# A change to a kernel

A Trainium2 kernel in raw Bass. Each change is traced through the code before it is run; then its result is given, and at the end why.

## The inputs

The reference program's inputs, by name, type and shape:

~~~text
x: float32 [64, 32, 256]
ctx_1024: float32 [64, 257, 256]
mask_Bx1xSxS2_bf0: bool [64, 1, 32, 257]
L0_xattn_q_w: float32 [256, 256]
L0_xattn_q_b: float32 [256]
L0_xattn_k_w: float32 [256, 256]
L0_xattn_k_b: float32 [256]
L0_xattn_v_w: float32 [256, 256]
L0_xattn_v_b: float32 [256]
L0_xattn_o_w: float32 [256, 256]
L0_xattn_o_b: float32 [256]
L0_attn_Wq: float32 [256, 256]
L0_attn_bq: float32 [256]
L0_attn_Wk: float32 [256, 256]
L0_attn_bk: float32 [256]
L0_attn_Wv: float32 [256, 256]
L0_attn_bv: float32 [256]
L0_attn_Wo: float32 [256, 256]
L0_attn_bo: float32 [256]
L0_ffn_weight: float8_e4m3fn [256, 256]
L0_ffn_weight_scale: float32 []
L0_ffn_bias: float32 [256]
L1_xattn_w_q: float32 [256, 256]
L1_xattn_b_q: float32 [256]
L1_xattn_w_k: float32 [256, 256]
L1_xattn_b_k: float32 [256]
L1_xattn_w_v: float32 [256, 256]
L1_xattn_b_v: float32 [256]
L1_xattn_w_o: float32 [256, 256]
L1_xattn_b_o: float32 [256]
L1_attn_gate_w1: float32 [256, 64]
L1_attn_gate_b1: float32 [64]
L1_attn_gate_w2: float32 [64, 32]
L1_attn_gate_b2: float32 [32]
L1_attn_U_w: float32 [256, 32]
L1_attn_V_w: float32 [256, 32]
L1_attn_conv_w: float32 [256, 3]
L1_attn_out_w: float32 [32, 256]
L1_attn_out_b: float32 [256]
L1_ffn_router_w: float32 [256, 8]
L1_ffn_router_b: float32 [8]
L1_ffn_sw1: float32 [256, 512]
L1_ffn_sb1: float32 [512]
L1_ffn_sw2: float32 [512, 256]
L1_ffn_sb2: float32 [256]
L1_ffn_rw1: float32 [8, 256, 512]
L1_ffn_rb1: float32 [8, 512]
L1_ffn_rw2: float32 [8, 512, 256]
L1_ffn_rb2: float32 [8, 256]
~~~

## The kernel

This version passes the check below. Parts that the changes do not touch are left out, as marked.

~~~python
from contextlib import ExitStack
import numpy as np
import concourse.bass as bass
from concourse import mybir
F32 = mybir.dt.float32
F32R = mybir.dt.float32r
BF16 = mybir.dt.bfloat16
I32 = mybir.dt.int32
U8 = mybir.dt.uint8
FP8 = mybir.dt.float8e4
ALU = mybir.AluOpType
ACT = mybir.ActivationFunctionType
AX = mybir.AxisListType
B, S, D = 64, 32, 256
SK = 257
SP = SK + SK % 2
P = 128
NT = B * S // P
BT = P // S
H, DH = 16, 16
G = H // BT
DO = DH + 1
L = BT
LAST = 32
KC = D // P
U = 4
R, GH = 32, 64
E, HID = 8, 512
HM = HID // P
TG = 4
TOP = 2
SLOTS = (TOP * B * S + E * (P - 1)) // P
# ... lines 33 to 36 left out
def build(nc, a):
    with ExitStack() as ctx:
        def sb(name, shape, dt=F32):
# ... lines 40 to 43 left out
        def x1_sb(name, shape, dt=F32):
# ... lines 45 to 48 left out
        psum = ctx.enter_context(nc.psum_tensor("psum", [P, 8, 512], F32))
        x = sb("x", [P, NT, D])
        ln_rstd = sb("ln_rstd", [P, NT])
        ident = sb("ident", [P, P])
# ... lines 53 to 64 left out
        def hold(eng, semaphore, count):
            if eng not in passed:
                passed[eng] = sem(f"passed_{len(passed)}")
            eng.wait_ge(semaphore, count)
            eng.sem_inc(passed[eng], 1)
# ... lines 70 to 82 left out
        def pool_rstd(pool, stats, count, g):
# ... lines 84 to 88 left out
            own = slice(g * U, (g + 1) * U)
# ... lines 90 to 143 left out
        def small_tensor(pe):
# ... lines 145 to 149 left out
            def step(n, live):
# ... lines 151 to 181 left out
                if live(0):
                    t, u = n(0)
                    c = layer(t)
                    kv = sm_cT if c.cross else sm_xT
# ... lines 186 to 199 left out
                    nc.tensor.matmul(psum[:, QK + t % 2, :], bias_pick[:], c.b_parts[:], start=False, stop=True,
                                     skip_group_check=True).then_inc(sm["qk_done"], 1)
                if live(0):
                    t, u = n(0)
                    c = layer(t)
                    kv = sm_cT if c.cross else sm_xT
# ... lines 206 to 281 left out
        def small_vector(dve):
            def bias(c):
# ... lines 284 to 288 left out
            def step(n, live):
# ... lines 290 to 360 left out
                if live(2):
                    t, u = n(2)
                    dve.wait_ge(sm["exp_ready"], t + 1)
                    if t >= U:
                        dve.wait_ge(sm["pv_done"], t - U + 1)
                    nc.vector.transpose(sm_pT[:, u, :], sm_p[:, u, :]).then_inc(sm["pT_ready"], 1)
# ... lines 367 to 374 left out
        def pool_bias(pool, norm_ready, x_biased, bias_ready, b_o):
            pool.wait_ge(bias_ready, 1)
            with pool.Fori(0, NT) as t:
                pool.wait_ge(norm_ready, t + 1)
                nc.gpsimd.tensor_tensor(x[:, t, :], x[:, t, :], b_o, ALU.add).then_inc(x_biased, 1)
        def small_bias(eng, c):
            def split(ins):
                ins.then_inc(sm["bias_split"], 1)
                split.count += 1
                eng.wait_ge(sm["bias_split"], split.count)
            split.count = 6 * smalls.index(c)
            low = slice(2 * S, P)
            eng.wait_ge(c.qk_bias_loaded, 16)
# ... lines 388 to 393 left out
        def small_pool(pool):
            for g in range(NT // U):
                pool_rstd(pool, x_stats, U * (g + 1), g)
                if g == 0:
                    pool.wait_ge(consts_loaded, 16 * 5)
                    nc.gpsimd.tensor_copy(bias_pick[:], bias_rows[:].broadcast_to([P, P])).then_inc(consts_cast, 1)
                    nc.gpsimd.tensor_copy(ident_b[:], ident[:]).then_inc(consts_cast, 1)
                    nc.gpsimd.tensor_copy(causal_b[:], causal[:]).then_inc(consts_cast, 1)
            for t in range(len(smalls) * NT):
# ... lines 403 to 406 left out
                nc.gpsimd.tensor_tensor(x[:, r, :], x[:, r, :], c.b_o[:], ALU.add).then_inc(sm["x_biased"], 1)
# ... lines 408 to 414 left out
                if t == 23:
                    pool.wait_ge(x1["last_high"], 1)
                    nc.gpsimd.tensor_tensor(x1_cls[1][:], x1_cl[:], x1_cls[0][:].bitcast(F32), ALU.subtract).then_inc(x1["last_split"], 1)
# ... lines 418 to 448 left out
        def ffn_magic(dve, i):
            for u in range(U):
                if i > 0:
                    dve.wait_ge(f8["q_ready"], U * (i - 1) + u + 1)
# ... lines 453 to 459 left out
        def ffn_outputs(dve, i):
            dve.wait_ge(f8["total_ready"], i + 1)
            for u in range(U):
                t = U * i + u
                dve.wait_ge(f8["out_done"], U * i + 2 * (u // 2 + 1))
                dve.wait_ge(f8["x_biased"], t + 1)
# ... lines 466 to 469 left out
        def ffn_vector(dve):
# ... lines 471 to 473 left out
            for i in range(ROUNDS):
# ... lines 475 to 479 left out
                for u in range(U):
                    dve.wait_ge(f8["added"], U * i + u + 1)
                    nc.vector.tensor_tensor(f8_q[:, u, :], f8_xn[:, i % 2, u, :], f8_magic[:, u, :], ALU.subtract).then_inc(f8["q_ready"], 1)
            x1_context(dve, 0, 0)
            ffn_outputs(dve, ROUNDS - 1)
        def ffn_pool(pool):
            pool.wait_ge(f8["w_ready"], 1)
            pool_rstd(pool, sm["stats_ready"], NT + 3 * U, 2)
            for i in range(ROUNDS):
# ... lines 489 to 494 left out
                for u in range(U):
                    t = U * i + u
                    pool.wait_ge(f8["norm_ready"], t + 1)
                    nc.gpsimd.tensor_tensor(x[:, t, :], x[:, t, :], f8_bias[:], ALU.add).then_inc(f8["x_biased"], 1)
# ... lines 499 to 502 left out
        def ffn_tensor(pe, i):
            pe.wait_ge(f8["w_ready"], 1)
            for v in range(PAIRS):
                pe.wait_ge(f8["q_ready"], U * i + 2 * v + 2)
# ... lines 507 to 513 left out
            for v in range(PAIRS):
# ... lines 515 to 517 left out
                for u in range(2 * v, 2 * v + 2):
                    for k in range(KC):
                        mm = nc.tensor.matmul(fed(u), f8_qT[:, u, k, :], f8_w[:, k, :], start=(k == 0), stop=(k == KC - 1),
                                              skip_group_check=True)
# ... lines 522 to 528 left out
        def ffn_scalar(act):
            def scale(i):
                act.wait_ge(f8["inv_ready"], i + 1)
                for u in range(U):
                    v = f8_xn[:, i % 2, u, :]
                    nc.scalar.activation(v, v, ACT.Identity, scale=f8_inv[:, u:u + 1]).then_inc(f8["scaled"], 1)
# ... lines 535 to 537 left out
            for i in range(ROUNDS):
                if i + 1 < ROUNDS:
                    scale(i + 1)
                for v in range(PAIRS):
# ... lines 542 to 544 left out
                    nc.scalar.activation(f8_qT[:, 2 * v:2 * v + 2, :, :].rearrange("p u k s -> p (u k s)"),
                                         psum[:, v, :].bitcast(BF16)[:, 0:2 * D], ACT.Copy).then_inc(f8["qT_ready"], 2)
# ... lines 547 to 564 left out
        x1_bk = x1_sb("x1_bk", [P, KC])
        x1_bv = x1_sb("x1_bv", [P, KC, P])
        x1_bo = x1_sb("x1_bo", [P, D])
        x1_ctx = x1_sb("x1_ctx", [P, KC, BT * SP])
        x1_cl = x1_sb("x1_cl", [P, KC, NT * LAST])
        x1_cls = [x1_sb(f"x1_cl{n}", [P, KC, NT * LAST], F32R) for n in ("h", "l")]
        x1_vl = x1_sb("x1_vl", [P, NT // U, D])
        x1_mask8 = x1_sb("x1_mask8", [P, BT * SK], U8)
        x1_wks = [x1_sb(f"x1_wk{n}", [P, KC, D], F32R) for n in ("h", "l")]
        x1_wvs = [x1_sb(f"x1_wv{n}", [P, KC, D], F32R) for n in ("h", "l")]
        row_pick = x1_sb("row_pick", [P, D])
        half_scale = x1_sb("half_scale", [P, 2])
# ... lines 577 to 584 stand in the diff
            pe.wait_ge(x1["weights_loaded"], 16 * 9)
            pe.wait_ge(sm["o_ready"], len(smalls) * NT)
            for k in range(KC):
                mm = nc.tensor.matmul(psum[:, 6, 0:D], x1_bv[:, k, :], x1_wo[:, k, :], start=(k == 0), stop=(k == KC - 1))
# ... lines 589 to 591 left out
        def x1_last_values(pe):
            pe.wait_ge(x1["last_split"], 1)
            pe.wait_ge(x1["w_split"], 4)
            for g in range(NT // U):
# ... lines 596 to 598 left out
                mm.then_inc(x1["vl_done"], 1)
        def x1_last_scalar(act):
            for v in range(PAIRS):
                act.wait_ge(x1["vl_done"], 2 * (v + 1))
                nc.scalar.activation(x1_vl[:, 2 * v:2 * v + 2, :].rearrange("p g c -> p (g c)"), psum[:, 4 + v, :],
                                     ACT.Copy).then_inc(x1["vl_ready"], 2)
        def queries_tensor(pe, i):
            if i == 0:
                pe.wait_ge(x1["vl_ready"], NT // U)
# ... lines 608 to 619 left out
            for m in range(KC):
                if i > 0:
                    pe.wait_ge(x1["q_ready"], KC * (i - 1) + m + 1)
# ... lines 623 to 634 left out
        def queries_scalar(act, i):
            if i > 0:
                act.wait_ge(x1["q_done"], KC * i)
            for v in range(PAIRS):
                act.wait_ge(x1["xT_done"], PAIRS * i + v + 1)
                nc.scalar.activation(x1_xT[:, :, v * 2 * P:(v + 1) * 2 * P].rearrange("p k (u s) -> p k u s", u=2),
                                     psum[:, 4 + v, :].rearrange("p (u k s) -> p k u s", u=2, k=KC), ACT.Copy).then_inc(x1["xT_ready"], 1)
            for m in range(KC):
                act.wait_ge(x1["q_done"], KC * i + m + 1)
                nc.scalar.activation(x1_qT[:, m, i * U * P:(i + 1) * U * P], psum[:, 6 + m, :], ACT.Identity,
                                     bias=x1_bq[:, m:m + 1]).then_inc(x1["q_ready"], 1)
        def context_high(act, t, par, k):
            act.wait_ge(x1["ctx_loaded"], 16 * (t + 1))
            nc.scalar.activation(x1_cs[par][0][:, k, :], x1_ctx[:, k, :], ACT.Copy).then_inc(x1["ctx_high"], 1)
# ... lines 649 to 674 stand in the diff
                    tile(t, t % 2, t > 0, t < NT, t < NT - 1)
                return
            tile(0, 0, False, True, True)
            with eng.Fori(0, (NT - 2) // 2) as i:
# ... lines 679 to 682 left out
        def exact(out, pairs, first, last, **kw):
            for n, (v, w) in enumerate(pairs):
                mm = nc.tensor.matmul(out, v, w, start=(first and n == 0), stop=(last and n == len(pairs) - 1), **kw)
            return mm
        def parts(v, w):
# ... lines 688 to 736 stand in the diff
                    pe.wait_ge(x1["max_ready"], J * t + G * b)
                for m in range(KC):
                    for rg in range(G):
                        rows = slice(32 * rg, 32 * rg + 32)
# ... lines 741 to 775 stand in the diff
                    mm = nc.tensor.matmul(psum[S * j:S * (j + 1), 7, 0:D], x1_plT[rows, j * S:(j + 1) * S], x1_vlbd[rows, (t - 1) // U, j, :],
                                          start=False, stop=True, skip_group_check=True)
# ... lines 778 to 805 stand in the diff
                    mix_turn(pe, 0)
                tile(t, *rest)
# ... lines 808 to 848 stand in the diff
                        if b == 0:
                            dve.wait_ge(x1["mask_ready"], 1 + t + 1)
                        hold(dve, x1["scores_done"], BT * t + b + 1)
                        for rg in range(G):
                            n = column(b, rg)
                            if before or b > 0:
                                hold(dve, x1["exp_ready"], J * t + G * (b - 1) + rg + 1)
                            nc.vector.tensor_tensor_reduce(out=x1_s[:, rg, :], in0=psum[:, 2 + rg, 0:SK], in1=x1_mask[par][:, b, :], scale=1.0,
                                                           scalar=-2 * MASKED, op0=ALU.add, op1=ALU.min,
                                                           accum_out=x1_nmax[:, par, n:n + 1]).then_inc(x1["max_ready"], 1)
                    if b == 0 and before:
                        dve.wait_ge(x1["exp_ready"], J * t)
                        nmax, rinv = x1_nmax[:, 1 - par, :], x1_rinv[:]
                        nc.vector.tensor_scalar(x1_void[:], nmax, 1e10, 0.0, ALU.mult, ALU.mult)
# ... lines 863 to 896 stand in the diff
            dve.wait_ge(x1["stats_ready"], NT)
        def x1_pool_weights(pool):
            pool.wait_ge(x1["weights_loaded"], 16 * 9)
            for w, (high, low) in ((x1_wk, x1_wks), (x1_wv, x1_wvs)):
# ... lines 901 to 903 left out
        def x1_context(eng, t, par):
            high, low = x1_cs[par]
            eng.wait_ge(x1["ctx_high"], KC * (t + 1))
            eng.tensor_tensor(low[:], x1_ctx[:], high[:].bitcast(F32), ALU.subtract).then_inc(x1["ctx_split"], 1)
        def x1_queries(pool, t, par):
            if isinstance(t, int) and t == 0:
                pool.wait_ge(tables_loaded, 16 * 3)
                pool.wait_ge(x1["q_ready"], KC)
            for half in range(2):
                for m in range(KC):
                    ins = nc.gpsimd.tensor_tensor(x1_qs[:, par, m, :, half * S:(half + 1) * S],
                                                  x1_qT[:, m, bass.ds(t * P, P)].rearrange("p (b s) -> p b s", s=S),
                                                  half_scale[:, half:half + 1].unsqueeze(2).broadcast_to([P, BT, S]), ALU.mult)
            ins.then_inc(x1["q_spread"], 1)
        def last_rows(pool):
            pool.wait_ge(x1["vl_ready"], NT // U)
            shape = [P, 2, BT, 2 * DH]
            for g in range(NT // U):
# ... lines 922 to 928 stand in the diff
            pool.wait_ge(x1["bias_ready"], 1)
            pool.wait_ge(x1["norm_ready"], NT)
            pool.wait_ge(x1["q_ready"], KC * NT // U)
            def tile(t, par, before, own, after):
                if after:
                    if before:
                        pool.wait_ge(x1["scores_done"], BT * t + 1)
                    x1_context(pool, t + 1, 1 - par)
                    x1_queries(pool, t + 1, 1 - par)
                if own:
                    row = x[:, bass.ds(t, 1), :].rearrange("p o c -> p (o c)")
                    nc.gpsimd.tensor_tensor(row, row, x1_bo[:], ALU.add).then_inc(x1["x_biased"], 1)
# ... lines 941 to 961 left out
        def mix_vector(dve):
# ... lines 963 to 966 left out
            def convolve(i):
                dve.wait_ge(mx["xT_ready"], U * (i + 1))
                for n, (j, to, source) in enumerate(((0, slice(1, S), slice(0, S - 1)), (2, slice(0, S - 1), slice(1, S)))):
                    for k in range(KC):
                        if n > 0:
                            dve.wait_ge(mx["conv_part"], KC * i + k + 1)
                        rows = lambda v: v[i % 2][:, k, :].rearrange("p (b s) -> p b s", s=S)
# ... lines 974 to 1007 left out
        def mix_tensor(pe):
            pe.wait_ge(mx["weights_loaded"], 16 * 7)
            pe.wait_ge(mx["one_ready"], 2)
            for i in range(ROUNDS):
# ... lines 1012 to 1035 left out
                for v in range(PAIRS):
                    for n in range(2):
                        u = 2 * v + n
                        mm = nc.tensor.matmul(mixed(v)[:, n * D:(n + 1) * D], mx_glob[:, u * P:(u + 1) * P], mx_wo[:], start=False, stop=True,
                                              skip_group_check=True)
                    mm.then_inc(mx["out_done"], 2)
        def mix_normalise(act, i):
            group_ready(act, "mix1", i)
            for u in range(U):
                t = U * i + u
                nc.scalar.activation(sm_xn[:, u, :], x[:, t, :], ACT.Identity, bias=ln_shift[:, t:t + 1],
                                     scale=ln_rstd[:, t:t + 1]).then_inc(mx["norm_ready"], 1)
        def mix_scalar(act):
            nc.scalar.preload_act_table(ACT.Sigmoid)
            act.wait_ge(mx["weights_loaded"], 16 * 7)
            def take(i):
                if i > 1:
                    act.wait_ge(mx["y_ready"], KC * (i - 1))
                for v in range(PAIRS):
                    act.wait_ge(mx["xT_done"], U * i + 2 * v + 2)
                    source = turned(v).rearrange("p (u k s) -> p k u s", u=2, k=KC)
                    own = slice(v * 2 * P, (v + 1) * 2 * P)
                    nc.scalar.activation(mx_xT[i % 2][:, :, own].rearrange("p k (u s) -> p k u s", u=2), source, ACT.Copy)
                    for k in range(KC):
                        ins = nc.scalar.activation(mx_y[i % 2][:, k, own].rearrange("p (u s) -> p u s", u=2), source[:, k], ACT.Copy,
# ... lines 1061 to 1064 left out
            for i in range(ROUNDS):
                act.wait_ge(mx["huv_done"], i + 1)
                nc.scalar.activation(mx_h[:], psum[0:GH, 1, :], ACT.Relu, bias=mx_b1[:, 0:1]).then_inc(mx["h_ready"], 1)
# ... lines 1068 to 1070 left out
                nc.scalar.activation(mx_gate[on_u, :], psum[on_u, 3, :], ACT.Sigmoid, bias=mx_b2[on_u, 0:1]).then_inc(mx["gate_ready"], 1)
# ... lines 1072 to 1077 left out
        def back_pool(pool):
            pool_rstd(pool, x1["stats_ready"], NT, ROUNDS - 1)
            for g in range(NG):
# ... lines 1081 to 1083 left out
                for u in range(U):
                    t = U * g + u
                    ready(pool, "norm_ready", t + 1)
                    nc.gpsimd.tensor_tensor(x[:, t, :], x[:, t, :], me_b2[:], ALU.add).then_inc(me["x_biased"], 1)
# ... lines 1088 to 1100 left out
        def ready(eng, name, n):
            eng.wait_ge(me[name], (NT if name in used or name in later else 2 * NT if name in early else 0) + n)
# ... lines 1103 to 1105 left out
        me_rows = nc.dram_tensor("moe1_rows", (NT * P, D), F32).ap()
# ... lines 1107 to 1142 left out
        def moe_take(act, g, v):
            n = PAIRS * g + v
            ready(act, "xT_done", n + 1)
            nc.scalar.activation(me_xT[:, :, n * 2 * P:(n + 1) * 2 * P].rearrange("p k (u s) -> p k u s", u=2),
                                 turned_tokens().rearrange("p (u k s) -> p k u s", u=2, k=KC),
                                 ACT.Copy).then_inc(me["xT_ready"], 1)
        def moe_exp(act):
            nc.scalar.preload_act_table(ACT.Exp)
            act.wait_ge(me["logits_read"], 1)
            nc.scalar.activation(me_pr[:], me_pr[:], ACT.Exp).then_inc(me["exp_ready"], 1)
        def moe_gates(dve):
# ... lines 1154 to 1157 left out
            nc.vector.tensor_tensor(me_pr[:], me_pr[:], me_st[:].unsqueeze(2).broadcast_to(wide), ALU.subtract).then_inc(me["logits_read"], 1)
            dve.wait_ge(me["exp_ready"], 1)
# ... lines 1160 to 1175 left out
        def moe_slots(dve):
            ready(dve, "counted", 1)
            wide = [P, E, NT]
            before, count = (counts(k).rearrange("p (e t) -> p e t", e=E) for k in range(2))
# ... lines 1180 to 1197 left out
            place = [P, TOP * NT, SLOTS]
            nc.vector.tensor_tensor(me_at, me_high[:].unsqueeze(2).broadcast_to(place),
                                    me_first[:].unsqueeze(1).broadcast_to(place), ALU.is_equal).then_inc(me["high_ready"], 1)
# ... lines 1201 to 1212 left out
        def tokens_here(c):
            here = [P, NT, P]
            n = slice(c * NT, (c + 1) * NT)
            nc.vector.tensor_tensor(me_here[:, n, :], me_low[:, n].unsqueeze(2).broadcast_to(here),
                              me_lane[:].unsqueeze(1).broadcast_to(here), ALU.is_equal).then_inc(me["here_ready"], 1)
        def moe_list(dve):
            ready(dve, "listed", 1)
            row, tile = (psum[:, 7, v * SLOTS:(v + 1) * SLOTS] for v in range(2))
# ... lines 1221 to 1226 left out
            nc.vector.tensor_scalar(me_token[:], me_goal[:], B * S - 1, None, ALU.bitwise_and).then_inc(me["list_ready"], 1)
# ... lines 1228 to 1320 left out
        def down_high(act, part):
# ... lines 1322 to 1324 left out
            for e in W2_ORDER[part * E // 2:(part + 1) * E // 2]:
                nc.scalar.activation(me_w2h[:, e, :], me_w[:, e, 1, :], ACT.Copy).then_inc(me["w2_high"], 1)
# ... lines 1327 to 1334 left out
        def slot_tensor(pe):
# ... lines 1336 to 1339 left out
            def turn(i):
                pe.wait_ge(row_loaded[i % SB], 16 * (i // SB + 1))
                if i >= 2:
                    ready(pe, "sT_ready", i - 1)
                for k in range(KC):
                    mm = nc.tensor.transpose(psum[:, 4 + i % 2, k * P:(k + 1) * P], me_row[:, i % SB, k * P:(k + 1) * P], ident[:])
                mm.then_inc(me["sT_done"], 1)
            turn(0)
            e = expert_of(pe, 0)
            for i in range(SLOTS + 1):
# ... lines 1350 to 1361 left out
                if i > 0:
# ... lines 1363 to 1367 left out
                    for m in range(HM):
                        cols = slice(m * D, (m + 1) * D)
# ... lines 1370 to 1374 left out
                own = e
                if i + 1 < SLOTS:
                    e = expert_of(pe, i + 1)
        def slot_scalar(act):
            def turn(i):
                ready(act, "sT_done", i + 1)
                if i >= 2:
                    ready(act, "s_up_done", i - 1)
                nc.scalar.activation(me_sT[:, i % 2].rearrange("p k s -> p (k s)"), psum[:, 4 + i % 2, 0:D], ACT.Copy).then_inc(me["sT_ready"], 1)
# ... lines 1384 to 1386 left out
            for i in range(SLOTS):
# ... lines 1388 to 1393 left out
                for m in range(HM):
                    ins = nc.scalar.activation(me_hT[:, i % 2, m, :], psum[:, i % 2, m * P:(m + 1) * P], ACT.Gelu,
                                               bias=me_eb1[:, bass.ds(e, 1), m:m + 1].rearrange("p e m -> p (e m)"))
# ... lines 1397 to 1400 left out
                nc.scalar.activation(me_hTh[:, i % 2], me_hT[:, i % 2], ACT.Copy).then_inc(me["s_h_high"], 1)
        def slot_vector(dve):
# ... lines 1403 to 1405 left out
            def up_weights(i):
# ... lines 1407 to 1409 left out
                nc.vector.tensor_copy(me_up[i % 2], me_w[:, bass.ds(e, 1), 0, :].rearrange("p e c -> p (e c)")).then_inc(me["up_w_ready"], 1)
# ... lines 1411 to 1436 left out
        def moe_pool(pool):
            ready(pool, "list_ready", 1)
            pool.wait_ge(me["rows_written"], 16 * NG)
            def gather(i):
                if i >= SB:
                    ready(pool, "sT_done", i - SB + 1)
                nc.gpsimd.indirect_dma_start(me_row[:, i % SB, :], None, me_rows,
                                             bass.IndirectOffsetOnAxis(me_token[:, i:i + 1], 0)).then_inc(row_loaded[i % SB], 16)
# ... lines 1445 to 1452 left out
        def moe_sync(sp):
# ... lines 1454 to 1464 left out
            rows = me_rows.rearrange("(t p) c -> p t c", p=P)
            for gr in range(NG):
                ready(sp, "norm_ready", TG * (gr + 1))
                sp.dma_start(rows[:, TG * gr:TG * (gr + 1), :], me_xn[:, TG * gr:TG * (gr + 1), :]).then_inc(me["rows_written"], 16)
# ... lines 1469 to 1482 left out
        with Scratch() as scratch:
# ... lines 1484 to 1514 left out
            sm_pT = scratch("sm_pT", [P, U, H * S])
            sm_o = scratch("sm_o", [P, U, D])
            sm_oT = scratch("sm_oT", [P, U, KC, P])
        with Scratch() as scratch:
            x1_p = scratch("x1_p", [P, J, SK])
            x1_k = scratch("x1_k", [P, 2, KC, SP])
            x1_s = scratch("x1_s", [P, G, SK])
            x1_xT = scratch("x1_xT", [P, KC, U * P])
            x1_qT = scratch("x1_qT", [P, KC, NT * P])
# ... lines 1524 to 1539 stand in the diff
            mx_gate = scratch("mx_gate", [GH + R, U * P])
            mx_sum = scratch("mx_sum", [GH + R, U * P])
            mx_gu = scratch("mx_gu", [GH + R, U * P])
            mx_glob = scratch("mx_glob", [GH + R, U * P])
        x1_weights.close()
# ... lines 1545 to 1719 left out
        def _(pool):
            pool.sem_inc(x1["mask_ready"], 1)
# ... lines 1722 to 1731 left out
def layout(inputs):
    f = {k: np.asarray(v) for k, v in inputs.items()}
    out = {}
    rows = lambda w: np.ascontiguousarray(w.reshape(KC, P, -1).transpose(1, 0, 2))
# ... lines 1736 to 1748 left out
    for name, q, k, v, o, perm in (
# ... lines 1750 to 1757 left out
        out[f"{name}_w_qkv"] = rows(np.concatenate([w[0][:, perm], w[1][:, perm], w[2]], axis=1))
        out[f"{name}_w_o"] = rows(w[3])
        out[f"{name}_b_qk"] = wide(np.concatenate([b[0][perm], b[1][perm]]))
        out[f"{name}_b_v"] = np.ascontiguousarray(np.broadcast_to(b[2].reshape(KC, P).T[:, :, None], (P, KC, P)))
        out[f"{name}_b_o"] = wide(b[3])
    out["ffn0_w"] = rows(f["L0_ffn_weight"].view(np.uint8).T).reshape(P, KC * D)
    out["ffn0_ws"] = np.ascontiguousarray(np.broadcast_to(f["L0_ffn_weight_scale"].reshape(1, 1), (P, 1)))
    out["ffn0_bias"] = wide(f["L0_ffn_bias"])
    by_lane = np.array([P * m + 32 * rg + DH * half + d for m in range(2) for half in range(2) for rg in range(G) for d in range(DH)])
# ... lines 1767 to 1773 stand in the diff
    out["xattn1_bv"] = np.ascontiguousarray(np.broadcast_to(f["L1_xattn_b_v"][by_pair].T[:, :, None], (P, KC, P)))
    out["xattn1_bo"] = wide(f["L1_xattn_b_o"])
    out["mix1_w"] = rows(np.concatenate([f["L1_attn_gate_w1"], f["L1_attn_U_w"], f["L1_attn_V_w"]], axis=1))
    out["mix1_b1"] = f["L1_attn_gate_b1"].reshape(GH, 1)
    out["mix1_w2"] = f["L1_attn_gate_w2"]
    out["mix1_b2"] = f["L1_attn_gate_b2"].reshape(R, 1)
    out["mix1_conv"] = rows(f["L1_attn_conv_w"])
    out["mix1_wo"] = np.concatenate([f["L1_attn_out_b"][None], np.zeros((GH - 1, D), np.float32), f["L1_attn_out_w"]])
    w1 = np.concatenate([f["L1_ffn_rw1"], f["L1_ffn_sw1"][None]]).reshape(E + 1, KC, P, HID).transpose(0, 2, 1, 3)
    w2 = np.concatenate([f["L1_ffn_rw2"], f["L1_ffn_sw2"][None]]).reshape(E + 1, HM, P, D).transpose(0, 2, 1, 3)
# ... lines 1784 to 1809 left out
    one = np.repeat(np.eye(BT * G, dtype=np.float32), DH, axis=1)
# ... lines 1811 to 1826 left out
~~~

## The check

Each version is built for the chip and then run in the instruction-level simulator with its race detector on. The run must end, and the outputs must be finite and agree with the reference within bounds. A version can fail by a data race, a semaphore race, a deadlock, NaN or inf, wrong values, a read of memory that it has not written, or a refusal by the build. The simulator fills memory that was never written with NaN and refuses most reads of bytes that still belong to an earlier tile.

## Change 1, to the kernel above

~~~diff
--- before.py
+++ after.py
@@ -577,8 +577,8 @@
         x1 = {s: sem(f"xattn1_{s}") for s in (
             "weights_loaded", "bias_product", "bias_ready", "norm_ready", "xT_done", "xT_ready", "q_done", "q_ready",
             "w_split", "ctx_loaded", "ctx_high", "ctx_split", "mask_loaded", "mask_ready",
-            "q_spread", "kv0_done", "kv1_done", "kv0_free", "kv1_free", "scores_done",
-            "max_ready", "exp_ready", "pT_done", "pT_ready", "pv_done", "last_done", "vlbd_ready", "rinv_ready", "last_high", "last_split", "vl_done", "vl_ready",
+            "q_spread", "k0_done", "k1_done", "k0_free", "k1_free", "vT_done", "vT_free", "scores_done",
+            "max_ready", "exp_ready", "pT_ready", "pv_done", "last_done", "vlbd_ready", "rinv_ready", "last_high", "last_split", "vl_done", "vl_ready",
             "heads_ready", "oT_ready", "x_biased", "stats_ready")}
         J = BT * G
         def x1_bias_product(pe):
@@ -649,26 +649,25 @@
         def mask(act, t, par):
             act.wait_ge(x1["mask_loaded"], 16 * (t + 1))
             nc.scalar.activation(x1_mask[par][:].rearrange("p b s -> p (b s)"), x1_mask8[:], ACT.Copy, scale=-MASKED).then_inc(x1["mask_ready"], 1)
-        PIECES = [("plT", 0, -1), ("k0", 1, 0), ("k1", 1, 0), ("v", 1, 0),
-                  ("k0", 2, 0), ("k1", 2, 0), ("v", 2, 0), ("out", 0, -1),
-                  ("k0", 3, 0), ("k1", 3, 0), ("v", 3, 0),
-                  ("k0", 0, 1), ("k1", 0, 1), ("v", 0, 1)]
-        LEAD = 11
+        PIECES = [("plT", 0, -1), ("k0", 1, 0), ("k1", 1, 0), ("k0", 2, 0), ("k1", 2, 0), ("out", 0, -1),
+                  ("k0", 3, 0), ("k1", 3, 0), ("k0", 0, 1), ("k1", 0, 1)]
+        LEAD = 8
         CB = BT // 2
+        KB = SK // S
         def column(b, rg):
             return (rg // CB) * 2 * BT + b * CB + rg % CB
-        def kv_bank(n):
+        def k_bank(n):
             return psum[:, n % 2, :]
         def place(kind, b=0):
             return next(n for n, (k, bb, _) in enumerate(PIECES) if (k, bb) == (kind, b))
-        def kv_count(n, t):
+        def k_count(n, t):
             return len(PIECES) // 2 * (t + 1) + n // 2 - (LEAD // 2 - 1)
-        def kv_free(eng, n, t):
-            eng.wait_ge(x1[f"kv{n % 2}_free"], kv_count(n, t))
-        def kv_done(eng, n, t):
-            eng.wait_ge(x1[f"kv{n % 2}_done"], kv_count(n, t))
-        def kv_taken(eng, n, t):
-            eng.wait_ge(x1[f"kv{n % 2}_free"], kv_count(n, t) + 1)
+        def k_free(eng, n, t):
+            eng.wait_ge(x1[f"k{n % 2}_free"], k_count(n, t))
+        def k_done(eng, n, t):
+            eng.wait_ge(x1[f"k{n % 2}_done"], k_count(n, t))
+        def k_taken(eng, n, t):
+            eng.wait_ge(x1[f"k{n % 2}_free"], k_count(n, t) + 1)
         def x1_tiles(eng, tile):
             if eng in (nc.tensor, nc.gpsimd):
                 for t in range(NT + 1):
@@ -688,49 +687,53 @@
             return ((v[0], w[0]), (v[0], w[1]), (v[1], w[0]))
         def x1_first_pieces(pe):
             pe.wait_ge(x1["w_split"], 4)
-            for k in ((LEAD - 1) % 2, 0, 1):
-                pe.sem_inc(x1[f"kv{k}_free"], 1)
-            pe.sem_inc(x1[f"kv{(LEAD - 1) % 2}_done"], 1)
+            for k in range(2):
+                pe.sem_inc(x1[f"k{k}_free"], 1)
             for n in range(LEAD, len(PIECES)):
                 x1_piece(pe, n, -1, 1, True)
         def x1_piece(pe, n, t, par, there):
             kind, b, whose = PIECES[n]
-            kv_free(pe, n, t)
-            if kind == "none" or not there:
-                pe.sem_inc(x1[f"kv{n % 2}_done"], 1)
-                pe.sem_inc(x1[f"kv{n % 2}_free"], 1)
+            k_free(pe, n, t)
+            if not there:
+                pe.sem_inc(x1[f"k{n % 2}_done"], 1)
+                pe.sem_inc(x1[f"k{n % 2}_free"], 1)
                 return
-            ct = x1_cs[(par + 1) % 2 if whose == 1 else par]
-            out = kv_bank(n)
-            if kind == "k0" and b == 0:
-                pe.wait_ge(x1["ctx_split"], t + 1 + 1)
+            out = k_bank(n)
             if kind in ("k0", "k1"):
+                ct = x1_cs[(par + 1) % 2 if whose == 1 else par]
+                if kind == "k0" and b == 0:
+                    pe.wait_ge(x1["ctx_split"], t + 1 + 1)
                 m = slice(int(kind[1]) * P, int(kind[1]) * P + P)
                 for k in range(KC):
                     mm = exact(out[:, 0:SP], parts([w[:, k, m] for w in x1_wks], [c[:, k, b * SP:(b + 1) * SP] for c in ct]),
                                k == 0, k == KC - 1)
-            elif kind == "v":
-                for c0 in range(2):
-                    cols = slice(b * SP + c0 * P, b * SP + (c0 + 1) * P)
-                    for k in range(KC):
-                        mm = exact(out[:, c0 * D:(c0 + 1) * D], parts([c[:, k, cols] for c in ct], [w[:, k, :] for w in x1_wvs]),
-                                   k == 0, k == KC - 1, skip_group_check=True)
             elif kind == "plT":
+                pe.wait_ge(x1["exp_ready"], J * t)
                 low = LAST * ((t - 1) % U)
                 mm = nc.tensor.matmul(out[low:low + J, 0:P], x1_p[:, :, SK - 1], ident[:], start=True, stop=True, skip_group_check=True)
             elif kind == "out":
-                pe.wait_ge(x1["oT_ready"], t + 1 + whose)
+                pe.wait_ge(x1["oT_ready"], t)
                 for k in range(KC):
                     mm = nc.tensor.matmul(out[:, 0:D], x1_oT[:, k * P:(k + 1) * P], x1_wo[:, k, :],
                                           start=(k == 0), stop=(k == KC - 1))
-            mm.then_inc(x1[f"kv{n % 2}_done"], 1)
+            mm.then_inc(x1[f"k{n % 2}_done"], 1)
+        def x1_values_turned(pe, n, ct):
+            b = n % BT
+            if n > 0:
+                pe.wait_ge(x1["vT_free"], n)
+            for m in range(KC):
+                for k in range(KC):
+                    mm = exact(psum[:, 6, m * D:(m + 1) * D], parts([w[:, k, m * P:(m + 1) * P] for w in x1_wvs],
+                                                                   [c[:, k, b * SP:b * SP + D] for c in ct]),
+                               k == 0, k == KC - 1, skip_group_check=True)
+            mm.then_inc(x1["vT_done"], 1)
         def x1_tensor(pe):
             pe.wait_ge(f8["x_updated"], NT)
             def piece(n, t, par, there):
                 x1_piece(pe, n, t, par, there)
             def scores(t, par, b):
                 for m in range(KC):
-                    kv_taken(pe, place(f"k{m}", b), t - (b == 0))
+                    k_taken(pe, place(f"k{m}", b), t - (b == 0))
                 if b == 0:
                     pe.wait_ge(x1["q_spread"], t + 1)
                 if not (isinstance(t, int) and t + b == 0):
@@ -741,35 +744,24 @@
                         mm = nc.tensor.matmul(psum[2 * S * m:2 * S * (m + 1), 2 + rg, 0:SK], x1_qs[rows, par, m, b, :],
                                               x1_k[rows, b % 2, m, 0:SK], start=True, stop=True, skip_group_check=True)
                 mm.then_inc(x1["scores_done"], 1)
-            def turn(t, b, c):
-                n = 2 * BT * t + 2 * b + c
-                if t + b + c == 0:
-                    pe.wait_ge(x1["q_ready"], KC * NT // U)
-                pe.wait_ge(x1["exp_ready"], J * t + G * b + CB * (c + 1))
-                if not (isinstance(n, int) and n == 0):
-                    pe.wait_ge(x1["pT_ready"], n)
-                for r in range(CB):
-                    for k in range(2):
-                        mm = nc.tensor.transpose(psum[:, 6, (2 * r + k) * P:(2 * r + k + 1) * P],
-                                                 x1_p[:, column(b, CB * c + r), k * P:(k + 1) * P], ident[:])
-                mm.then_inc(x1["pT_done"], 1)
-            def values(t, b, c):
-                pe.wait_ge(x1["pT_ready"], 2 * BT * t + 2 * b + c + 1)
-                if c == 0:
-                    kv_taken(pe, place("v", b), t - (b == 0))
-                    if b == 0 and not (isinstance(t, int) and t == 0):
-                        pe.wait_ge(x1["heads_ready"], t)
-                for r in range(CB):
-                    rg = CB * c + r
+            def values(t, b):
+                i = BT * t + b
+                pe.wait_ge(x1["pT_ready"], 2 * (i + 1))
+                pe.wait_ge(x1["vT_free"], i + 1)
+                if b == 0 and t > 0:
+                    pe.wait_ge(x1["heads_ready"], t)
+                for rg in range(G):
                     n = column(b, rg)
-                    for k in range(2):
+                    c, r = rg // CB, rg % CB
+                    for kb in range(KB):
                         for j in range(L):
-                            mm = nc.tensor.matmul(psum[S * j:S * (j + 1), 7, n * DH:(n + 1) * DH], x1_pT[:, c, r, k, j * S:(j + 1) * S],
-                                                  x1_v[:, b % 2, k, (j * G + rg) * DH:(j * G + rg + 1) * DH],
-                                                  start=(b == 0 and rg == 0 and k == 0), stop=False, skip_group_check=True)
+                            own = slice(S * j, S * (j + 1))
+                            mm = nc.tensor.matmul(psum[own, 7, n * DH:(n + 1) * DH], x1_pT[own, b % 2, c, r, kb, :],
+                                                  x1_v[own, b % 2, c, kb, r * DH:(r + 1) * DH],
+                                                  start=(b == 0 and rg == 0 and kb == 0), stop=False, skip_group_check=True)
                 mm.then_inc(x1["pv_done"], 1)
             def last_key(t):
-                kv_taken(pe, place("plT"), t)
+                k_taken(pe, place("plT"), t)
                 pe.wait_ge(x1["vlbd_ready"], (t - 1) // U + 1)
                 rows = slice(LAST * ((t - 1) % U), LAST * ((t - 1) % U + 1))
                 for j in range(L):
@@ -778,28 +770,24 @@
                 mm.then_inc(x1["last_done"], 1)
             def tile(t, par, before, own, after):
                 for b in range(BT):
+                    here = own if b < BT - 1 else after
+                    if b == 0:
+                        piece(place("plT"), t, par, before)
                     if own:
                         scores(t, par, b)
-                    if b == 0:
-                        piece(0, t, par, before)
-                        if before:
-                            values(t - 1, BT - 1, 1)
-                    elif own:
-                        values(t, b - 1, 1)
-                    here = own if b < BT - 1 else after
+                    if b > 0 and own or b == 0 and before:
+                        values(t - (b == 0), (b - 1) % BT)
                     k = place("k0", (b + 1) % BT)
                     piece(k, t, par, here)
                     if b == 0 and before:
                         last_key(t)
                     piece(k + 1, t, par, here)
-                    if own:
-                        turn(t, b, 0)
-                    piece(k + 2, t, par, here)
+                    if here:
+                        x1_values_turned(pe, BT * t + b + 1, x1_cs[par if b < BT - 1 else 1 - par])
                     if b == 1:
                         piece(place("out"), t, par, before)
-                    if own:
-                        turn(t, b, 1)
-                        values(t, b, 0)
+            pe.wait_ge(x1["q_ready"], KC * NT // U)
+            x1_values_turned(pe, 0, x1_cs[0])
             def tile_or_turn(t, *rest):
                 if t == NT:
                     pe.wait_ge(x1["max_ready"], J * NT)
@@ -808,41 +796,49 @@
             x1_tiles(pe, tile_or_turn)
         def x1_scalar(act):
             nc.scalar.preload_act_table(ACT.Exp)
-            def take_values(n, t):
-                b = PIECES[n][1]
-                kv_done(act, n, t)
-                nc.scalar.activation(x1_v[:, b % 2, :, :].rearrange("p c n -> p (c n)"), kv_bank(n),
-                                     ACT.Copy).then_inc(x1[f"kv{n % 2}_free"], 1)
-            take_values(place("v", 0), -1)
+            def take_keys(b, t):
+                for m in range(KC):
+                    n = place(f"k{m}", b)
+                    k_done(act, n, t)
+                    nc.scalar.activation(x1_k[:, b % 2, m, :], k_bank(n)[:, 0:SP], ACT.Identity,
+                                         bias=x1_bk[:, m:m + 1]).then_inc(x1[f"k{n % 2}_free"], 1)
+            take_keys(0, -1)
             def tile(t, par, before, own, after):
                 for b in range(BT):
                     if b == 0 and before:
                         n = place("plT")
-                        kv_done(act, n, t)
-                        nc.scalar.activation(x1_plT[:], kv_bank(n)[:, 0:P], ACT.Copy).then_inc(x1[f"kv{n % 2}_free"], 1)
+                        k_done(act, n, t)
+                        nc.scalar.activation(x1_plT[:], k_bank(n)[:, 0:P], ACT.Copy).then_inc(x1[f"k{n % 2}_free"], 1)
                     if own:
                         for rg in range(G):
                             n = column(b, rg)
                             act.wait_ge(x1["max_ready"], J * t + G * b + rg + 1)
                             nc.scalar.activation(x1_p[:, n, :], x1_s[:, rg, :], ACT.Exp, bias=x1_nmax[:, par, n:n + 1], scale=-1.0,
                                                  accum_out=x1_sum[:, par, n:n + 1]).then_inc(x1["exp_ready"], 1)
+                    if own if b < BT - 1 else after:
+                        take_keys((b + 1) % BT, t)
                     if not after and own and b == 2:
                         mix_normalise(act, 0)
                     if after and b in (0, 1):
                         context_high(act, t + 1, 1 - par, b)
                     if after and b == 2:
                         mask(act, t + 1, 1 - par)
-                    if own if b < BT - 1 else after:
-                        take_values(place("v", (b + 1) % BT), t)
             x1_tiles(act, tile)
         def x1_vector(dve):
-            def take_keys(b, t):
-                for m in range(KC):
-                    n = place(f"k{m}", b)
-                    kv_done(dve, n, t)
-                    nc.vector.tensor_scalar(x1_k[:, b % 2, m, :], kv_bank(n)[:, 0:SP], x1_bk[:, m:m + 1], None,
-                                            ALU.add).then_inc(x1[f"kv{n % 2}_free"], 1)
-            take_keys(0, -1)
+            def take_values(t, b):
+                i = BT * t + b
+                dve.wait_ge(x1["vT_done"], i + 1)
+                if not (isinstance(i, int) and i < 2):
+                    dve.wait_ge(x1["pv_done"], i - 1)
+                nc.vector.transpose(x1_v[:, b % 2].rearrange("p c k r -> p (c k r)"), psum[:, 6, :]).then_inc(x1["vT_free"], 1)
+            def turn(t, b, c):
+                i = BT * t + b
+                n = column(b, CB * c)
+                hold(dve, x1["exp_ready"], J * t + G * b + CB * (c + 1))
+                if not (isinstance(i, int) and i < 2):
+                    dve.wait_ge(x1["pv_done"], i - 1)
+                nc.vector.transpose(x1_pT[:, b % 2, c].rearrange("p r k s -> p r (k s)"), x1_p[:, n:n + CB, 0:KB * S]).then_inc(x1["pT_ready"], 1)
+            take_values(0, 0)
             def tile(t, par, before, own, after):
                 for b in range(BT):
                     if own:
@@ -863,34 +859,30 @@
                         nc.vector.reciprocal(rinv, x1_sum[:, 1 - par, :]).then_inc(x1["rinv_ready"], 1)
                         dve.wait_ge(x1["rinv_ready"], 2 * t - 1)
                         nc.vector.tensor_tensor(rinv, rinv, x1_void[:], ALU.add).then_inc(x1["rinv_ready"], 1)
-                    if own if b < BT - 1 else after:
-                        take_keys((b + 1) % BT, t)
+                    if own:
+                        turn(t, b, 0)
                     if b == 0 and before:
                         dve.wait_ge(x1["rinv_ready"], 2 * t)
                         dve.wait_ge(x1["last_done"], t)
                         nc.vector.tensor_tensor(x1_o[:].rearrange("p (n d) -> p n d", d=DH),
                                                 psum[:, 7, 0:D].rearrange("p (n d) -> p n d", d=DH),
                                                 x1_rinv[:].unsqueeze(2).broadcast_to([P, J, DH]), ALU.mult).then_inc(x1["heads_ready"], 1)
-                    for c in range(2):
-                        if b == 1 and c == 1 and before:
-                            n = place("out")
-                            kv_done(dve, n, t)
-                            hold(dve, x1["x_biased"], t)
-                            row = x[:, bass.ds(t - 1, 1), :].rearrange("p o c -> p (o c)")
-                            nc.vector.tensor_tensor(row, kv_bank(n)[:, 0:D], row, ALU.add).then_inc(x1[f"kv{n % 2}_free"], 1)
-                        if not own:
-                            continue
-                        n = 2 * BT * t + 2 * b + c
-                        dve.wait_ge(x1["pT_done"], n + 1)
-                        if not (isinstance(n, int) and n < 2):
-                            dve.wait_ge(x1["pv_done"], n - 1)
-                        nc.vector.tensor_copy(x1_pT[:, c].rearrange("p r k s -> p (r k s)"), psum[:, 6, :]).then_inc(x1["pT_ready"], 1)
+                    if b == 1 and before:
+                        n = place("out")
+                        k_done(dve, n, t)
+                        hold(dve, x1["x_biased"], t)
+                        row = x[:, bass.ds(t - 1, 1), :].rearrange("p o c -> p (o c)")
+                        nc.vector.tensor_tensor(row, k_bank(n)[:, 0:D], row, ALU.add).then_inc(x1[f"k{n % 2}_free"], 1)
+                    if own:
+                        turn(t, b, 1)
+                    if own if b < BT - 1 else after:
+                        take_values(t, b + 1)
                     if b == 0 and before:
                         dve.wait_ge(x1["heads_ready"], t)
                         nc.vector.transpose(x1_oT[:], x1_o[:]).then_inc(x1["oT_ready"], 1)
                     if b == BT - 1 and before:
                         n = place("out")
-                        hold(dve, x1[f"kv{n % 2}_free"], kv_count(n, t) + 1)
+                        hold(dve, x1[f"k{n % 2}_free"], k_count(n, t) + 1)
                         nc.vector.bn_stats(bn_out[:, bass.ds(t - 1, 1), :].rearrange("p o c -> p (o c)"),
                                            x[:, bass.ds(t - 1, 1), :].rearrange("p o c -> p (o c)")).then_inc(x1["stats_ready"], 1)
             x1_tiles(dve, tile)
@@ -922,7 +914,7 @@
                 for j in range(L):
                     ins = nc.gpsimd.tensor_tensor(
                         x1_vlbd[:, g, j, :].rearrange("p (c b r) -> p c b r", c=2, b=BT),
-                        x1_vl[:, g, j * 2 * 2 * DH:(j + 1) * 2 * 2 * DH].rearrange("p (c r) -> p c r", c=2).unsqueeze(2).broadcast_to(shape),
+                        x1_vl[:, g, :].rearrange("p (c j r) -> p c j r", c=2, j=L)[:, :, j, :].unsqueeze(2).broadcast_to(shape),
                         row_pick[:].rearrange("p (c b r) -> p c b r", c=2, b=BT), ALU.mult)
                 ins.then_inc(x1["vlbd_ready"], 1)
         def x1_pool(pool):
@@ -1524,16 +1516,16 @@
             x1_mask = [scratch(f"x1_mask{n}", [P, BT, SK], BF16) for n in range(2)]
             x1_cs = [[scratch(f"x1_ctx{par}{n}", [P, KC, BT * SP], F32R) for n in ("h", "l")] for par in range(2)]
             x1_qs = scratch("x1_qs", [P, 2, KC, BT, 2 * S])
-            x1_v = scratch("x1_v", [P, 2, 2, D])
+            x1_v = scratch("x1_v", [P, 2, 2, KB, 2 * DH])
             x1_vlbd = scratch("x1_vlbd", [P, NT // U, L, D])
             x1_nmax = scratch("x1_nmax", [P, 2, J])
             x1_sum = scratch("x1_sum", [P, 2, J])
             x1_rinv = scratch("x1_rinv", [P, J])
             x1_void = scratch("x1_void", [P, J])
-            x1_pT = scratch("x1_pT", [P, 2, 2, 2, P])
             x1_plT = scratch("x1_plT", [P, P])
             x1_o = scratch("x1_o", [P, D])
             x1_oT = scratch("x1_oT", [P, D])
+            x1_pT = scratch("x1_pT", [P, 2, 2, 2, KB, S])
         with Scratch() as scratch:
             mx_xT, mx_y = ([scratch(f"mx_{v}{n}", [P, KC, U * P]) for n in range(2)] for v in ("xT", "y"))
             mx_h = scratch("mx_h", [GH, U * P])
@@ -1767,7 +1759,8 @@
     by_pair = by_lane.reshape(4, 2, 2 * DH).transpose(1, 0, 2).reshape(KC, P)
     for n in "qk":
         out[f"xattn1_w{n}"] = rows(f[f"L1_xattn_w_{n}"].T)
-    out["xattn1_wv"] = rows(f["L1_xattn_w_v"].T[:, by_lane])
+    by_block = by_lane.reshape(4, 2, 2 * DH).transpose(1, 0, 2).reshape(-1)
+    out["xattn1_wv"] = rows(f["L1_xattn_w_v"].T[:, by_block])
     out["xattn1_wo"] = np.ascontiguousarray(f["L1_xattn_w_o"].T[by_pair].transpose(1, 0, 2))
     out["xattn1_bq"] = np.ascontiguousarray(f["L1_xattn_b_q"].reshape(KC, P).T)
     out["xattn1_bk"] = np.ascontiguousarray(f["L1_xattn_b_k"].reshape(KC, P).T)
~~~

### Trace

1. The diff, in order.
 - Semaphores: `kv*` becomes `k0/k1_done/free`; `vT_done/vT_free` are new; `pT_done` goes.
 - `PIECES` has 10 entries, `LEAD` = 8, `KB` = 8; helpers are renamed and count on `k*`.
 - `x1_piece` loses "v"; `x1_values_turned` writes bank 6.
 - PE `turn` goes; `values` contracts over 32 rows into bank 7; plT precedes scores.
 - ACT takes keys into `x1_k`; DVE transposes bank 6 into `x1_v` and `x1_p` into `x1_pT`.
 - `last_rows` re-indexes `x1_vl`; `x1_v` is reshaped; `x1_pT` doubles and moves last; `xattn1_wv` is permuted.

2. Piece counts. `k_count(n,t)` = 5(t+1) + n//2 - 3. For n=8 and n=9 at t=-1 it is 1, met by the two initial `sem_inc`. Piece 0 at t=0 needs `k0_free` 2, reached when ACT takes piece 8. Piece 2 taken makes it 4, as `scores(0,1)` asks. Piece 8 at t=0 is the sixth `k0_done`, and the formula gives 6. Out is n=5 on bank 1, between 3 and 7. At t=16 the unused pieces bump both semaphores only after `k_free`, so no increment overtakes a taker.

3. Value layout. `by_lane` index is 64j + 16rg + d. `by_block` puts it at 128c + 32j + 16r + d, with c=rg//2 and r=rg%2. `x1_values_turned` puts channel 32j+16r+d of half m=c on partitions and 256 keys along bank 6. A 32x32 block transpose gives partition 32j+key and free (c, kb, 16r+d), exactly `x1_v[own, b % 2, c, kb, r*DH:...]`. `by_pair` has the same flat order, so bias and `x1_wo` still agree. `last_rows` now reads (c j r), matching the new columns.

4. Probability layout. Scores land on partition 64m+32half+s = 32j+s. Transposing 256 keys gives `x1_pT[32j+key, ..., kb, s]`. `column(b,2c)` = 8c+2b and the next column is rg=2c+1, so `n:n+CB` is right. Sizes match: 2 x 256 each side. The Trainium skill does not say whether the builder takes a three-dimensional transpose operand; 256 is a whole number of 32-blocks and the operand stays on one partition axis, so this is a residual risk.

5. Bank 7 accumulation. For each j, `start` is set only at b=0, rg=0, kb=0 and clears quadrant j. Later columns overwrite on clear bits, then accumulate over kb; last_key adds. Row tile j writes only quadrant j. The Trainium skill's PSUM page measured the collision for different row tiles in the same bank and quadrant, while the vendor's warning quoted there is wider (same bank). Last_key uses another row tile on these quadrants, but the 128-row matmuls of a key piece stand between when `own` holds. At t=16 that piece is skipped, and `last_key` follows `values(15,3)` after waits only. (t-1)%U = 3 then, so row tile 3 meets quadrants 0 to 2 of `values`. `k_taken` and `vlbd_ready` may already be satisfied. That remains a hardware-level doubt; whether the simulator models it is not shown.

6. Bank 6. Item 0 waits `q_ready` 8, after ACT read the queries from banks 6 and 7. Item n waits `vT_free` n. Two m groups share the bank, but the second `start` comes after the first group has ended, and only bits are cleared. Closed.

7. Buffer reuse in the middle, i=4t+b. `take_values(i+1)` waits `pv_done` i, so values(i-1) has left that slot of `x1_v`. `turn(i)` waits `pv_done` i-1, covering values(i-2) for `x1_pT`. ACT writes `x1_k[(b+1)%2]` after exps of i, hence after scores(i) and scores(i-1). `x1_cs[1-par]` for t+1 is rewritten after exps of (t,0), later on PE than the b=3 values of t-1.

8. Could the loop deadlock? At step i PE needs keys from ACT step i-1, maxes of i-1, turns of i-1 and `vT_free` i+1. DVE at step i needs scores(i), exps(i), then `vT_done` i+2, which PE reaches after values(i-1). At b=1, out waits piece 3's taking, which follows exps(t,1) and maxes(t,1); DVE issues those before it waits for out. `values_turned` precedes out and `oT_ready` t comes at b=0. No cycle.

9. `x1_p` reuse inside the loop. Exp of (t+1,0) waits maxes that follow `turn(t,3,1)` on DVE, whose queue is strict FIFO with a held next start. The plT read precedes scores on PE, whose matmuls complete in order. This explains the move of plT.

10. Who frees `x1_p` for the next phase? Scratch tenants share memory; each block's first names are `x1_p` and `mx_xT0, mx_xT1, mx_y0, mx_y1`. If both blocks start at one base, `mx_xT0` is bytes 0 to 4095 and `mx_y0` is 8192 to 12287. `turn(15,3,0)` reads columns 6 and 7 of `x1_p`; column 7 starts at 7 x 1028 = 7196 and 256 keys end at 8220. So bytes 8192 to 8219 are shared with `mx_y0[:, 0, ...]`, written by ACT in `take(0)`.

11. Is that pair ordered? ACT's printed waits for `take(0)` are mix weights and `mx["xT_done"]`. PE issues `mix_turn(pe, 0)` after `pe.wait_ge(x1["max_ready"], J * NT)`. The 256th max comes on DVE before `turn(15,3,0)`. ACT's tile 16 waits only for plT, and that piece waits `exp_ready` 256 and stands ahead of values(15,3), the sole waiter on those turns. Before the change the turns' reads of `x1_p` were PE transposes ahead of `mix_turn` in order, so `xT_done` covered them; moving them to DVE removes that cover. `turn(15,3,1)` reads 14392 to 16443, which meets only `mx_y1`, and round 1's transposes follow values(15,3) on PE. The gap is therefore the 28 bytes of `mx_y0`.

12. What could close it? The loads behind `mx["weights_loaded"]`, the body of `mix_turn` and `Scratch`'s placement are left out; a late weight load could order it. No printed line does.

13. Space. The x1 scratch sums to about 118,016 bytes, 4096 more than before; the full total cannot be formed from the printed lines.

14. Weighing. Layouts, counts and loop waits agree. The weakest place is the DVE read of `x1_p` in the last turn against ACT's first `mx_y0` write, unordered in every printed line. The transpose operand form and the row tiles at t=16 rank lower. A data race is the likelier end, with a pass close behind should an unseen line order the hand-over.

Verdict before the run: it fails with a data race (chance of passing: 46 in 100).

### Result

The version failed with a data race.

~~~text
PsumBankConflict: PSUM bank conflict (core 0): PE WRITE(psum) and the earlier PE WRITE(psum) both use PSUM bank 7, partitions 32-63, and nothing orders them: the earlier instruction is PE instruction #4333 and engine PE is only synchronized with PE instructions through #4199. PSUM collision: two Tensor Engine matmuls from different row tiles (stationary operands at SBUF partitions 32 and 0, tiling mode 32x32) write the same PSUM bank quadrant (partitions 32-63 and 32-63) without ordering. The PE array runs different row tiles of one tiling mode concurrently; on trn2 this is NRT error 1004 (PSUM_COLLISION) at 4 or more fp32 columns per matmul and silently wrong sums at 1-2 columns.
Prior Instruction I-5152 :  PE Matmult out=[dt.float32@psum_set+134896:[[4096, 32], [1, 16]]] in=[dt.float32@x1_v_set+33776:[[1024, 32], [1, 16]], dt.float32@x1_pT_set+67552:[[2048, 32], [1, 32]]] start_tensor_calc=False stop_tensor_calc=False tile_size=(32, 32) tile_position=(32, 32) 
Current Instruction I-5165 :  PE Matmult out=[dt.float32@psum_set+134656:[[4096, 32], [1, 256]]] in=[dt.float32@x1_vlbd_set+256:[[4096, 32], [1, 256]], dt.float32@x1_plT_set+32:[[128, 32], [1, 32]]] start_tensor_calc=False stop_tensor_calc=True tile_size=(32, 32) tile_position=(0, 32) 
~~~

## Trying a fix

The message names two writes of bank 7, partitions 32-63. I-5152 reads `x1_v` and `x1_pT` from partition 32: `values`, b=3, rg=3, kb=7, j=1. I-5165 reads `x1_plT` from partition 0: `last_key`, j=1, with (t-1)%U = 0. Step 5 saw this pairing but let the 128-row key matmuls between order it; for this checker they do not. `k_taken(pe, place("plT"), t)` orders only the plT matmul, ahead of eight score matmuls and `values`, which fits #4199 against #4333. The changed `values`, contracting over 32 rows, set it off. `last_key` must wait for `pv_done` BT * t, the count of values(t-1,3); the way back already has `heads_ready`. The hand-over of step 11 is likely open too, so `mix_turn` must wait for every turn.

~~~diff
--- before.py
+++ after.py
@@ -763,4 +763,5 @@
             def last_key(t):
                 k_taken(pe, place("plT"), t)
+                pe.wait_ge(x1["pv_done"], BT * t)
                 pe.wait_ge(x1["vlbd_ready"], (t - 1) // U + 1)
                 rows = slice(LAST * ((t - 1) % U), LAST * ((t - 1) % U + 1))
@@ -792,4 +793,5 @@
                 if t == NT:
                     pe.wait_ge(x1["max_ready"], J * NT)
+                    pe.wait_ge(x1["pT_ready"], 2 * BT * NT)
                     mix_turn(pe, 0)
                 tile(t, *rest)
~~~

values(t-1,3) makes `pv_done` 4t just before `last_key(t)`, and the next increment follows the wait on PE, so the new wait is met and races with nothing. The 64 steps raise `pT_ready` to 128; the last turn needs `pv_done` 62, from values(15,1), which PE issued in tile 15, so no cycle arises. `xT_done` then covers the reads of `x1_p` by the turns. The chief risk is a later fault in the left-out hand-over to the mix phase, or wrong values. Chance of passing: 80 in 100.

The patched version passed the check.

The run confirms that the two waits together pass; the patched version was not run on a chip. The `pv_done` wait cures the reported fault. The patch was not tried without the `pT_ready` hunk, so the need for it is not proven; that "`xT_done` then covers the reads" guesses at the left-out `mix_turn`. It holds `mix_turn` behind the last turns.

## Why change 1 failed

The Trainium skill's PSUM page reports the collision of different row tiles in one bank and quadrant as measured and leaves ordering to software. Before the change `x1_pT[:, ...]` made `values` full-row, so `values` was not in the same mode as `last_key`. With full-row matmuls between and matmuls completing in order, harm from the reported pair is unclear; where those are skipped, at t = 16, chip harm is possible (not run).

The trace in hindsight. The verdict was right, but for a cause that the message does not report: steps 10 to 12 decided it on `x1_p` against `mx_y0`.

Step 5 named the real mechanism, but its "stand between when `own` holds" narrowed the doubt to t = 16. The reported pair is at t = 1, with those matmuls between. Step 14's "the row tiles at t=16 rank lower" is false as a ranking: a row-tile pair was reported first. Its "loop waits agree" is false too, since `last_key` had no wait for the end of `values`. Step 9's "held next start" is false: by the VectorE page, printed operands all starting at partition 0 are not held. Its "This explains the move of plT" does not follow: before and after the change ACT takes plT, behind its done count, before the exps of (t,0), which already orders that read.

Steps 10 to 12 rested partly on left-out placement and `mix_turn`. In the patched version PE waits for all 128 turns before `mix_turn`, which likely closes that gap. Step 11's "meets only `mx_y1`" is false by step 10's own placement: `mx_y1` would end at byte 16383, so the last 60 bytes read lie beyond it, in `mx_h` if that follows; ACT writes `mx_h` only after `huv_done`. Step 4's operand doubt is settled for the builder, which accepted it.

To carry over. When a matmul's contraction is cut from 128 rows to a row tile, list every other row-tiled matmul that writes the same PSUM bank and quadrant. Require a completion wait or an explicit drain between different row tiles of one tiling mode that write the same PSUM bank and quadrant, and do not count full-row matmuls in between as ordering for this checker.
